# A change to a kernel

A Trainium2 kernel in raw Bass. Each change is traced through the code before it is run; then its result is given, and at the end why.

## The inputs

The reference program's inputs, by name, type and shape:

~~~text
L0_attn_x: float32 [16, 1024, 512]
L0_attn_Wq: float32 [512, 512]
L0_attn_bq: float32 [512]
L0_attn_Wk: float32 [512, 512]
L0_attn_bk: float32 [512]
L0_attn_Wv: float32 [512, 512]
L0_attn_bv: float32 [512]
L0_attn_Wo: float32 [512, 512]
L0_attn_bo: float32 [512]
L0_ffn_gate_w: float32 [8, 512]
L0_ffn_w1: float32 [8, 512, 512]
L0_ffn_b1: float32 [8, 512]
L0_ffn_w2: float32 [8, 512, 512]
L0_ffn_b2: float32 [8, 512]
~~~

## The kernel

This version passes the check below. Parts that the changes do not touch are left out, as marked.

~~~python
from contextlib import ExitStack
import numpy as np
import concourse.bass as bass
import concourse.mybir as mybir
F32 = mybir.dt.float32
F32R = mybir.dt.float32r
I32 = mybir.dt.int32
ALU = mybir.AluOpType
ACT = mybir.ActivationFunctionType
AXX = mybir.AxisListType.X
P = 128
# ... lines 12 to 17 stand in the diff
E = 8
EH = E // 2
DH = D // 2
HW = DH + EH
# ... lines 22 to 24 left out
CREDIT = 2
NBANK = 6
# ... lines 27 to 32 left out
HEADS_OF_PASSES = [(g, j) for a in range(2) for h in range(2) for g in (2 * a, 2 * a + 1) for j in (2 * h, 2 * h + 1)]
NUM_ROWS = [((2 * a + col // 2) * HPG + 2 * h + col % 2) * HD + e for h in range(2) for a in range(2)
            for col in range(HPG) for e in range(HD)]
def scores_of(c):
    return [("S", (c, j)) for j in range(HPG)]
# ... lines 38 to 60 left out
USES = ring_uses()
BANK = {u: n % NBANK for n, u in enumerate(USES)}
# ... lines 63 to 69 left out
def uses_of(parts):
    if parts == ("attn",):
        return ring_uses_alone()
    return [u for u in USES if u[0] != "SKIP" and part_of(*u) in parts]
def per_bank(parts):
# ... lines 75 to 82 stand in the diff
        return self.parts == ("attn",)
    def bank(self, u):
        return BANK_ALONE[u] if self.alone() else BANK[u]
    def lin(self, k, off, c=0):
        return self.i * (2 * k) + (k * off + c)
    def before(self, k):
        return self.base[k] if isinstance(self.i, int) else self.i * (2 * per_bank(ALL)[k]) + self.base[k]
    def use(self, u):
        k = self.bank(u)
        rank = sum(self.bank(v) == k for v in uses_of(self.parts)[:uses_of(self.parts).index(u)])
        n = self.base[k] + rank
        return n if isinstance(self.i, int) else self.i * (2 * per_bank(ALL)[k]) + n
    def claimed(self, u):
        return self.use(u) + CREDIT
    def freed(self, u):
        return self.use(u) + (1 + CREDIT)
    def filled(self, u):
        return self.use(u) + 1
def banks_of(*kinds):
    return sorted({BANK[u] for u in USES if u[0] in kinds})
class Sem:
    def __init__(self, handle, credit=0):
        self.handle, self.credit = handle, credit
    def at(self, n):
        n = n + self.credit
        assert not isinstance(n, int) or n > 0, "a wait that holds from the start"
        return n
CHOOSE_STEPS, SHIFTED, Z_LINKS = 19, 2, 6
def attention(nc, ctx, io, n_blocks, keepers, capacity):
    z_all, ident, ones, keep, any_kept = (keepers[n] for n in ("z_all", "ident", "ones", "keep", "any_kept"))
    x_t = io["x"].rearrange("(n p) d -> n p d", p=P)
# ... lines 114 to 120 stand in the diff
    def ps(name, shape):
        return ctx.enter_context(nc.psum_tensor(name, shape, F32))[:]
    def sem(name, credit=0):
        return Sem(ctx.enter_context(nc.semaphore(name)), credit)
# ... lines 125 to 133 left out
    q_div = sb("q_div", [P, 2, KD, BT])
    k_t = sb("k_t", [P, 2, KD, BT])
    k_sum = sb("k_sum", [P, KD, BT])
    k_carry = sb("k_carry", [P, KD])
    e_tmp = sb("e_tmp", [P, 2, BT])
# ... lines 139 to 145 stand in the diff
    res = sb("res", [P, 2, D])
    den = sb("den", [P, BT // 2])
# ... lines 148 to 154 stand in the diff
    head_cols = sb("head_cols", [P, 2, HD])
    spread = sb("spread", [P, 2, P], F32R)
    bias = sb("bias", [P, 2, KD])
# ... lines 158 to 176 left out
    count = sb("count", [P, 6, E])
    top_prob = sb("top_prob", [P, 8 * TPB])
    z_a = sb("z_a", [P, TPB, E])
    z_b = sb("z_b", [P, TPB, E])
    neg_half = sb("neg_half", [P, TPB])
# ... lines 182 to 188 stand in the diff
        return ap.to_broadcast([ap.shape[0], ap.shape[1], n])
    def repeat(ap, n):
        return ap.unsqueeze(1).to_broadcast([ap.shape[0], n, ap.shape[1]])
    stages = {"wk_t": k_t[:, 0], "wq_t": q_raw, "wv_t": v_tok, "wo_t": k_t[:, 1], "wo": q_div[:, 0]}
    split_of = {"wk_t": w_k, "wq_t": w_q, "wv_t": w_v, "wo_t": w_o}
    BY_COLUMNS = ("wk_t", "wq_t")
    SPLITS = [(name, g) for g in range(KD) for name in BY_COLUMNS] + [("wv_t", None), ("wo_t", None)]
    LOADS = SPLITS[:-2] + [("wo", None)] + SPLITS[-2:]
    w_load = {(name, g): sem(f"load_{name}{'' if g is None else g}") for name, g in LOADS}
    ready = {name: sem(f"ready_{name}") for name in split_of}
    col_load, row_load, ident_set, const_set = (sem("col_load"), sem("row_load"), sem("ident_set"),
# ... lines 200 to 206 stand in the diff
    gate_columns = {"wv_t": lambda ap: ap[:, :, :, DH:HW],
                    "wo_t": lambda ap: ap.rearrange("p k h w -> p (k h) w")[:, :, DH:HW]}
    def weights(name, g):
        stage, w = stages[name], split_of[name]
        if name in BY_COLUMNS:
            cols = slice(g * P, (g + 1) * P)
# ... lines 213 to 228 left out
    def split_high(act, name, g=None):
        act.wait_ge(w_load[name, g].handle, 16)
        stage, parts = weights(name, g)
        act.activation(parts[0], stage, ACT.Copy).then_inc(high_split.handle, 1)
    def split_low(dve, name, g=None):
        dve.wait_ge(high_split.handle, SPLITS.index((name, g)) + 1)
        stage, parts = weights(name, g)
# ... lines 236 to 249 left out
    def set_from_constants(dve):
        dve.wait_ge(const_set.handle, CONSTS)
        rows = row_of_group.rearrange("p (s h j) -> p s h j", s=2, h=2)
# ... lines 253 to 264 left out
        dve.tensor_copy(g_sum, num_ps[:, 1, 0:E]).then_inc(ready["wo_t"].handle, 1)
        dve.tensor_copy(g_bo, num_ps[:, 1, E:2 * E]).then_inc(ready["wo_t"].handle, 1)
# ... lines 267 to 274 left out
    def sum_columns(pe):
        pe.wait_ge(bias_set.handle, BIASES)
        pe.wait_ge(const_set.handle, CONSTS)
        for f in range(KD):
            mm = pe.matmul(num_ps[:, 1, 0:2 * E], ones, gates[:, f, :], start=f == 0, stop=f == KD - 1)
        mm.then_inc(gate_sums.handle, 1)
# ... lines 281 to 284 left out
        pool.affine_select(out=ident, in_=ident, compare_op=ALU.not_equal, fill=1.0, base=0,
                           pattern=[[-1, P]], channel_multiplier=1).then_inc(ident_set.handle, 1)
    def set_constants(pool):
        n = [2]
        def link(ins):
            ins.then_inc(const_set.handle, 1)
# ... lines 291 to 299 stand in the diff
        link(pool.affine_select(out=head_of_row, in_=head_of_row, compare_op=ALU.is_ge, fill=0.0, base=HD - 1,
                                pattern=[[HD, HPG]], channel_multiplier=-1))
        link(pool.memset(head_cols, 0.0))
# ... lines 303 to 308 left out
        for g in range(KD):
            link(pool.affine_select(out=row_of_group, in_=row_of_group, compare_op=ALU.not_equal, fill=1.0,
                                    base=-g * HD, pattern=[[-1, 2 * 2 * HPG]], channel_multiplier=1))
# ... lines 312 to 314 left out
    full = [sem(f"ring_full{k}") for k in range(NBANK)]
    free = [sem(f"ring_free{k}", CREDIT) for k in range(NBANK)]
    x_load = [sem(f"x_load{c}") for c in range(TPB)]
    xf_load, rows_out, rows_load = sem("xf_load"), sem("rows_out"), sem("rows_load")
    res_load = [sem(f"res_load{n}") for n in range(2)]
    stored = [sem(f"stored{n}", 16) for n in range(2)]
    x_stat, x_aggr, x_var, x_rstd, x_centred, x_normed = (sem("x_stat"), sem("x_aggr"), sem("x_var"),
                                                          sem("x_rstd"), sem("x_centred"), sem("x_normed"))
# ... lines 323 to 329 stand in the diff
    o_hi, o_lo, res_bias = sem("o_hi"), sem("o_lo", CREDIT), sem("res_bias")
    x1_stat, x1_aggr = sem("x1_stat", CREDIT), sem("x1_aggr")
    gx_link, gx_done, z_link, z_done = sem("gx_link"), sem("gx_done", CREDIT), sem("z_link"), sem("z_done", CREDIT)
    waited = {e.engine: sem(f"waited_{n}") for n, e in enumerate((nc.sync, nc.vector, nc.gpsimd))}
# ... lines 334 to 336 left out
    base_m1 = [int(k < TPB) for k in range(NBANK)]
    base_0 = [a + b for a, b in zip(base_m1, per_bank(("proj", "turn")))]
    def base_at(t):
        return [a + b * t for a, b in zip(base_0, per_bank(ALL))]
# ... lines 341 to 363 stand in the diff
    z_rstd, z_last = sem("z_rstd"), sem("z_last")
    scratch = (den, rden_high.bitcast(F32))
    PARTS = [(0, 8), (8, 16), (16, 24), (24, n_blocks - 3), (n_blocks - 3, n_blocks - 1), (n_blocks - 1, n_blocks)]
    def part_begun(t):
        return [m for m, (a, b) in enumerate(PARTS[:4]) if b == t]
# ... lines 369 to 374 left out
    def _(sp):
# ... lines 376 to 390 left out
        def spread_moments(st):
# ... lines 392 to 397 left out
            rows = moments_dram[a % 2].rearrange("(o p) c s -> o (p c s)", o=1).to_broadcast([P, P * TPB * 2])
            sp.dma_start(x_rows.rearrange("q p c s -> q (p c s)"), rows).then_inc(rows_load.handle, 16)
        def send_keys(b, c):
            if (b, c) not in KEY_TILES:
                return
            n = KEY_TILES.index((b, c))
            sp.wait_ge(keys_turned.handle, n + 1)
            if n > 1:
                sp.wait_ge(keys_in[n % 2].handle, 16 * HPG * (n // 2))
            sp.dma_start(keys_dram[n % 2], k_turned).then_inc(keys_out.handle, 16)
        def fetch_keys(b, c):
            if (b, c) not in KEY_TILES:
                return
            n = KEY_TILES.index((b, c))
# ... lines 412 to 418 stand in the diff
                             ).then_inc(keys_in[n % 2].handle, 16)
        def load_res(st, off, c):
            if not (off == 0 and c < 2 and isinstance(st.i, int)):
                sp.wait_ge(stored[c % 2].handle, stored[c % 2].at(st.lin(TPB // 2 * 16, off, c // 2 * 16)))
                sp.sem_inc(waited[sp.engine].handle, 1)
                sp.wait_ge(x1_stat.handle, x1_stat.at(st.lin(TPB, off, c - 1)))
# ... lines 425 to 427 left out
        def store(st, c):
            u = ("O", (c, 1))
            sp.wait_ge(free[st.bank(u)].handle, st.freed(u))
# ... lines 431 to 433 left out
        def body(st):
# ... lines 435 to 447 left out
            for c in range(TPB):
                last = c == TPB - 1
                nxt = (t + 1, 0) if last else (t, c + 1)
                if c == 0 and not st.alone():
# ... lines 452 to 455 left out
                    if st.has("turn"):
                        load_features(st)
                if c == 1 and not st.alone():
                    send_keys(t, 2)
                if not st.has("proj") and c:
# ... lines 461 to 472 stand in the diff
                    send_keys(t + 1, 0)
                    fetch_keys(t + 1, 0)
                if last and t == n_blocks - 2:
                    send_keys(t + 1, 1)
                    fetch_keys(t + 1, 1)
# ... lines 478 to 483 left out
        for s in stored:
            sp.wait_ge(s.handle, s.at(n_blocks * TPB // 2 * 16))
            sp.sem_inc(waited[sp.engine].handle, 1)
    @block.tensor
    def _(pe):
        def turn_first(c):
            pe.wait_ge(free[c].handle, free[c].at(0))
            pe.wait_ge(x_normed.handle, x_normed.at(c + 1))
            for k in range(KD):
                mm = pe.transpose(ring[:, c, k * P:(k + 1) * P], x_tok[:, c, k * P:(k + 1) * P], ident)
            mm.then_inc(full[c].handle, 1)
        def project(st, kind, g):
# ... lines 496 to 500 left out
            for k in range(KD):
                for a, b in ((0, 0), (0, 1), (1, 0)):
                    mm = pe.matmul(bank, w[a][:, k, g * P:(g + 1) * P], xt[b][:, k, :],
# ... lines 504 to 506 left out
        def two_halves(st, kind, c, rows, w):
            for h in range(2):
# ... lines 509 to 515 left out
                for k, a, b in terms:
                    if st.alone() and a == 1 and n == 2 * KD:
                        pe.wait_ge(o_lo.handle, o_lo.at(st.lin(TPB, st.off, c + 1)))
                    mm = pe.matmul(bank[:, 0:HW], rows[a](k), w[b][:, k, h, :],
# ... lines 520 to 522 left out
        def chunks(st, c, *places):
            for kind, j in chunks_of(c, *places):
                name = f"w{kind.lower()}_t"
                if name in BY_COLUMNS and not st.has("attn"):
                    pe.wait_ge(ready[name].handle, j + 1)
                elif j == 0 and not st.has("attn"):
                    pe.wait_ge(ready[name].handle, READY[name])
                if kind != "V":
                    project(st, kind, j)
                else:
                    two_halves(st, "V", j, [lambda k, h=h: xt[h][:, k, j * P:(j + 1) * P] for h in range(2)], w_v)
        def denominators(st):
# ... lines 535 to 537 left out
            pe.wait_ge(prod.handle, prod.at(st.lin(KD, st.off + 1, KD)))
            for g in range(KD):
                for s in range(2):
                    mm = pe.matmul(bank[g * HD:(g + 1) * HD, 0:BT // 2], head_cols[:, s],
                                   k_sum[:, g, s * BT // 2:(s + 1) * BT // 2], start=s == 0, stop=s == 1,
                                   tile_position=(0, g * HD))
            mm.then_inc(full[st.bank(u)].handle, 1)
        def spread_reciprocals(st):
            pe.wait_ge(rden_parts.handle, rden_parts.at(st.lin(1, st.off + 1, 1)))
            for g in range(KD):
                pe.wait_ge(free[BANK[("R", g)]].handle, st.claimed(("R", g)))
            for s in range(2):
                for g in range(KD):
                    k, rows = BANK[("R", g)], slice(g * HD, (g + 1) * HD)
                    mm = pe.matmul(ring[:, k, s * BT // 2:(s + 1) * BT // 2], spread[rows, s], rden[rows],
                                   start=True, stop=True, skip_group_check=True, tile_position=(g * HD, 0))
# ... lines 554 to 605 stand in the diff
                for c in range(TPB):
                    turn_first(c)
                return
            for c in range(TPB):
                last = c == TPB - 1
                if proj:
                    if c == 0 and not attn:
                        for k in range(TPB):
# ... lines 614 to 629 stand in the diff
                    sum_columns(pe)
                if c == 2 and proj:
                    denominators(st)
                if not last and attn:
                    scores(st, st.off, c + 1)
                if last and proj:
                    scores(st, st.off + 1, 0)
                if proj:
                    chunks(st, c, 2, 3)
# ... lines 639 to 649 stand in the diff
        run(pe, body)
        for m in range(len(PARTS)):
            pe.wait_ge(chosen.handle, chosen.at((m + 1) * CHOOSE_STEPS - 1))
            mm = pe.matmul(ring[:, 0, 0:E], ones, count[:, m], start=m == 0, stop=m == len(PARTS) - 1)
        mm.then_inc(counted.handle, 1)
    @block.scalar
    def _(act):
        def relu_exp(st, kind, g):
            u, m = (kind, g), kind == "K"
            act.wait_ge(full[st.bank(u)].handle, st.filled(u))
            bank = ring[:, st.bank(u)]
            if g:
                act.wait_ge(free[BANK[(kind, g - 1)]].handle, st.freed((kind, g - 1)))
            else:
                for k in banks_of(kind):
                    act.wait_ge(free[k].handle, free[k].at(st.before(k)))
# ... lines 666 to 669 left out
        def split_first_high(c):
            act.wait_ge(full[c].handle, full[c].at(1))
            act.activation(xt[0][:, :, c * P:(c + 1) * P], ring[:, c].rearrange("p (k t) -> p k t", k=KD),
                           ACT.Copy).then_inc(xt_hi.handle, 1)
        def split_x_high(st, c):
            act.wait_ge(full[BANK[("V", (c, 1))]].handle, st.filled(("V", (c, 1))))
# ... lines 676 to 684 stand in the diff
        def chunks(st, c, *places):
            for kind, j in chunks_of(c, *places):
                if kind != "V":
                    relu_exp(st, kind, j)
        def body(st):
            attn, proj, turns = (st.has(p) for p in ALL)
            if not attn and not proj:
                for c in range(TPB):
                    split_first_high(c)
# ... lines 694 to 699 stand in the diff
                if last and turns:
                    split_x_high(st, 0)
                    split_x_high(st, 1)
# ... lines 703 to 713 stand in the diff
                    act.wait_ge(full[st.bank(u)].handle, st.filled(u))
                    for m in part_begun(st.off - 1):
                        act.wait_ge(chosen.handle, (m + 1) * CHOOSE_STEPS)
# ... lines 717 to 723 stand in the diff
                if proj:
                    chunks(st, c, 2, 3)
                if last and turns:
# ... lines 727 to 730 left out
        def split_first():
            for name, g in SPLITS[1:2 * KD]:
                split_high(act, name, g)
            act.wait_ge(bias_set.handle, BIASES)
        load_biases(act)
        split_high(act, "wk_t", 0)
        run(act, body, split_first)
        exponential(act, 5)
    @block.vector
    def _(dve):
# ... lines 741 to 747 stand in the diff
            dve.wait_ge(full[st.bank(u)].handle, st.filled(u))
            bank = ring[:, st.bank(u)]
            dve.wait_ge(phi_exp.handle, phi_exp.at(st.lin(2 * KD, st.off + 1, phi_index(kind, g) + 1)))
            par = (st.off + 1) % 2
            out = k_t[:, par, g] if m else q_raw[:, g]
            dve.scalar_tensor_tensor(out, bank, bias[:, m, g:g + 1], e_tmp[:, m], ALU.add, ALU.max).then_inc(free[st.bank(u)].handle, 1)
        def key_sums(st, g):
            par = (st.off + 1) % 2
            out = k_t[:, par, g]
            n = st.lin(KD, st.off + 1, g + 1)
            dve.wait_ge(free[BANK[("K", g)]].handle, st.freed(("K", g)))
            start = 0.0 if par == 0 else k_carry[:, g:g + 1]
            dve.tensor_tensor_scan(k_sum[:, g], out, out, start, ALU.add, ALU.max).then_inc(k_scan.handle, 1)
# ... lines 761 to 770 left out
        def chunks(st, c, *places):
            for kind, j in chunks_of(c, *places):
                if kind == "V":
                    values(st, j)
                else:
                    phi(st, kind, j)
                if kind == "K":
                    key_sums(st, j)
        def turn_keys(b, c):
            if (b, c) not in KEY_TILES:
                return
            n = KEY_TILES.index((b, c))
            if n:
                dve.wait_ge(keys_out.handle, 16 * n)
            dve.transpose(k_turned.rearrange("p j (g b) -> p g j b", g=KD),
                          k_t[:, b % 2, :, c * P:(c + 1) * P].rearrange("p g (j a) -> p g j a", j=HPG)
                          ).then_inc(keys_turned.handle, 1)
# ... lines 788 to 798 left out
        def split_first_low(c):
            dve.wait_ge(xt_hi.handle, xt_hi.at(c + 1))
            t = slice(c * P, (c + 1) * P)
            dve.tensor_tensor(xt[1][:, :, t], ring[:, c].rearrange("p (k t) -> p k t", k=KD),
                              xt[0].bitcast(F32)[:, :, t], ALU.subtract).then_inc(free[c].handle, 1)
# ... lines 804 to 808 left out
        def moments(st, tiles):
            a = st.off + 2
            for c in tiles:
                dve.wait_ge(x_load[c].handle, x_load[c].at(st.lin(16, a, 16)))
                dve.bn_stats(stats[:, c], x_tok[:, c]).then_inc(x_stat.handle, 1)
            if tiles[0] == 0:
                dve.wait_ge(gx_done.handle, gx_done.at(st.lin(1, a - 1)))
            for c in tiles:
# ... lines 817 to 827 stand in the diff
        def residual(st, c):
            if c == 0:
                dve.wait_ge(z_done.handle, z_done.at(st.lin(1, st.off)))
            dve.wait_ge(res_bias.handle, res_bias.at(st.lin(TPB, st.off, c + 1)))
            for h in range(2):
                u = ("O", (c, h))
                dve.wait_ge(full[st.bank(u)].handle, st.filled(u))
                bank = ring[:, st.bank(u)]
                cols = slice(h * DH, (h + 1) * DH)
                dve.tensor_tensor(res[:, c % 2, cols], bank[:, 0:DH], res[:, c % 2, cols], ALU.add)
                dve.tensor_tensor(gate_o[:, c, h * EH:(h + 1) * EH], bank[:, DH:HW],
                                             g_bo[:, h * EH:(h + 1) * EH], ALU.add).then_inc(free[st.bank(u)].handle, 1)
        def residual_moments(st, c):
            dve.wait_ge(free[st.bank(("O", (c, 1)))].handle, st.freed(("O", (c, 1))))
            dve.bn_stats(stats1[:, c], res[:, c % 2]).then_inc(x1_stat.handle, 1)
            dve.wait_ge(x1_stat.handle, x1_stat.at(st.lin(TPB, st.off, c + 1)))
# ... lines 844 to 928 left out
        def body(st):
# ... lines 930 to 938 left out
            for c in range(TPB):
                last = c == TPB - 1
# ... lines 941 to 943 left out
                if c < 2 and attn and proj:
                    turn_keys(st.off, c + 1)
                if last and proj:
                    divide(st)
# ... lines 948 to 960 stand in the diff
                if c == 2 and proj:
# ... lines 962 to 977 stand in the diff
                    turn_keys(st.off + 1, 1)
                if c == 2 and proj:
                    dve.wait_ge(rden_hi.handle, rden_hi.at(st.lin(1, st.off + 1, 1)))
                    dve.scalar_tensor_tensor(rden, rden_high.bitcast(F32), lo_rows, den,
                                             ALU.mult, ALU.add).then_inc(rden_parts.handle, 1)
# ... lines 983 to 989 left out
                if proj:
                    chunks(st, c, 2, 3)
                if last and turns:
                    split_x_low(st, 3)
                if last and not attn:
                    split_low(dve, "wo_t")
# ... lines 996 to 1003 stand in the diff
                    for m in part_begun(st.off - 1):
                        choose(m, range(6, 13))
                if last and proj:
# ... lines 1007 to 1027 left out
    def _(pool):
# ... lines 1029 to 1048 left out
        def linked(s, st, off, per):
            n = [0]
            def link(ins):
                n[0] += 1
                ins.then_inc(s.handle, 1)
                pool.wait_ge(s.handle, s.at(st.lin(per, off, n[0])))
            return link
        def gate_in(st):
            b = (st.off + 1) % 2
            link = linked(gx_link, st, st.off + 1, 3)
# ... lines 1059 to 1070 left out
        def logits(st):
            b = st.off % 2
            link = linked(z_link, st, st.off, Z_LINKS)
# ... lines 1074 to 1090 left out
        def chunks(st, c, *places):
            for use in chunks_of(c, *places):
                if use in PRODUCTS:
                    products(st, use[1])
        def body(st):
# ... lines 1096 to 1099 left out
            for c in range(TPB):
                last = c == TPB - 1
# ... lines 1102 to 1125 left out
def experts(nc, io, n_blocks, keepers):
    wts, keep, any_kept, moments, ident = (keepers[n] for n in ("z_all", "keep", "any_kept", "moments", "ident"))
    out_b = io["out"].rearrange("(n c p) d -> n p c d", c=TPB, p=P)
    with ExitStack() as ctx:
        def sb(name, shape, dt=F32):
            return ctx.enter_context(nc.sbuf_tensor(name, shape, dt))[:]
        def sem(name, credit=0):
            return Sem(ctx.enter_context(nc.semaphore(name)), credit)
# ... lines 1134 to 1144 left out
        pt = ctx.enter_context(nc.psum_tensor("e_pt", [P, TPB, 512], F32))[:]
        ph = ctx.enter_context(nc.psum_tensor("e_ph", [P, 2, 512], F32))[:]
        py = ctx.enter_context(nc.psum_tensor("e_py", [P, 2, 512], F32))[:]
# ... lines 1148 to 1168 left out
        def _(sp):
            def body(i):
                sp.wait_ge(out_store.handle, out_store.at(i * 16))
                sp.sem_inc(passed[sp.engine].handle, 1)
                sp.dma_start(acc, out_b[i, :, :, :]).then_inc(x1_load.handle, 16)
                def load(n, uses, e, idx):
                    sp.wait_ge(y_added.handle, y_added.at((idx - 1) * TPB))
                    sp.sem_inc(passed[sp.engine].handle, 1)
                    for dst, src in ((w1[:, n], io["w1_t"]), (w2[:, n], io["w2_t"])):
                        sp.dma_start(dst, src[e, :, :].rearrange("(k p) d -> p k d", p=P)
                                     ).then_inc(w_load[n].handle, 16)
                    with nc.allow_non_contiguous_dma("a column of biases"):
                        sp.dma_start(b1[:, n], io["b1"][e, :].rearrange("(k p) -> p k", p=P)
                                     ).then_inc(w_load[n].handle, 16)
                    sp.dma_start(b2[:, n], io["b2"][bass.ds(e, 1), :].to_broadcast([P, D])
                                 ).then_inc(w_load[n].handle, 16)
                over_experts(sp, i, load)
                sp.wait_ge(y_added.handle, y_added.at((i + 1) * (E * TPB)))
                sp.sem_inc(passed[sp.engine].handle, 1)
                sp.dma_start(out_b[i, :, :, :], acc).then_inc(out_store.handle, 16)
# ... lines 1189 to 1194 left out
        def _(dve):
            def body(i):
                tiles = bass.ds(i * TPB, TPB)
                dve.wait_ge(x1_load.handle, x1_load.at((i + 1) * 16))
                dve.sem_inc(passed[dve.engine].handle, 1)
                dve.tensor_copy(mom, moments[:, tiles, :]).then_inc(copied.handle, 1)
                dve.tensor_tensor(wt, wts[:, tiles, :], keep.unsqueeze(1).to_broadcast([P, TPB, E]),
                                               ALU.mult).then_inc(copied.handle, 1)
                dve.wait_ge(copied.handle, copied.at((i + 1) * 2))
                dve.sem_inc(passed[dve.engine].handle, 1)
                for c in range(TPB):
                    dve.tensor_scalar(norm[:, c], acc[:, c], mom[:, c, 0:1], mom[:, c, 1:2],
                                                   ALU.subtract, ALU.mult).then_inc(normed.handle, 1)
                def add(n, uses, e, idx):
                    for c in range(TPB):
                        m = idx * TPB + c
                        dve.wait_ge(y_full.handle, y_full.at(m + 1))
                        dve.sem_inc(passed[dve.engine].handle, 1)
                        dve.wait_ge(y_added.handle, y_added.at(m))
                        dve.sem_inc(passed[dve.engine].handle, 1)
                        dve.tensor_tensor(y_b, py[:, c % 2], b2[:, n], ALU.add).then_inc(y_bias.handle, 1)
                        dve.wait_ge(y_bias.handle, y_bias.at(m + 1))
                        dve.sem_inc(passed[dve.engine].handle, 1)
                        dve.scalar_tensor_tensor(acc[:, c], y_b, wt[:, c, bass.ds(e, 1)], acc[:, c],
                                                               ALU.mult, ALU.add).then_inc(y_added.handle, 1)
                over_experts(dve, i, add)
# ... lines 1221 to 1223 left out
        def _(pe):
            def body(i):
                for c in range(TPB):
# ... lines 1227 to 1229 left out
                    for k in range(KD):
                        mm = pe.transpose(pt[:, c, k * P:(k + 1) * P], norm[:, c, k * P:(k + 1) * P], ident)
                    mm.then_inc(turned.handle, 1)
                def expert(n, uses, e, idx):
                    for g in range(KD):
# ... lines 1235 to 1238 left out
                        for k in range(KD):
                            mm = pe.matmul(ph[:, g % 2], w1[:, n, k, g * P:(g + 1) * P], xt[:, k],
# ... lines 1241 to 1253 left out
            def body(i):
                for c in range(TPB):
                    act.wait_ge(turned.handle, turned.at(i * TPB + c + 1))
                    act.activation(xt[:, :, c * P:(c + 1) * P],
                                                    pt[:, c].rearrange("p (k t) -> p k t", k=KD), ACT.Copy).then_inc(turned_out.handle, 1)
                def hidden(n, uses, e, idx):
                    for g in range(KD):
                        act.wait_ge(h_full.handle, h_full.at(idx * KD + g + 1))
                        act.activation(hid[:, g], ph[:, g % 2], ACT.Silu, bias=b1[:, n, g:g + 1]).then_inc(h_out.handle, 1)
                over_experts(act, i, hidden)
# ... lines 1264 to 1268 left out
        def sb(name, shape, dt=F32):
            return keep.enter_context(nc.sbuf_tensor(name, shape, dt))[:]
# ... lines 1271 to 1297 left out
~~~

## The check

Each version is built for the chip and then run in the instruction-level simulator with its race detector on. The run must end, and the outputs must be finite and agree with the reference within bounds. A version can fail by a data race, a semaphore race, a deadlock, NaN or inf, wrong values, a read of memory that it has not written, or a refusal by the build. The simulator fills memory that was never written with NaN and refuses most reads of bytes that still belong to an earlier tile.

## Change 1, to the kernel above

~~~diff
--- before.py
+++ after.py
@@ -12,6 +12,7 @@
 HEADS, HD = 16, 32
 D = HEADS * HD
 KD = D // P
+HT = P // 2
 HPG = P // HD
 TPB = 4
 BT = TPB * P
@@ -75,8 +76,8 @@
     return [sum(BANK[u] == k for u in uses_of(parts)) for k in range(NBANK)]
 ALL = ("attn", "proj", "turn")
 class Step:
-    def __init__(self, i, off, parts, base):
-        self.i, self.off, self.parts, self.base = i, off, parts, base
+    def __init__(self, i, off, parts, base, prev=None):
+        self.i, self.off, self.parts, self.base, self.prev = i, off, parts, base, prev
     def has(self, part):
         return part in self.parts
     def alone(self):
@@ -114,7 +115,7 @@
     x_feat = io["x_t"].rearrange("(k p) t -> p k t", p=P)
     moments_dram = nc.dram_tensor("moments_rows", (2, P, TPB, 2), F32, kind="Internal").ap()
     keys_dram = nc.dram_tensor("keys_turned", (2, P, TPB, P), F32, kind="Internal").ap()
-    KEY_TILES = [(b, c) for b in range(n_blocks) for c in range(TPB) if b % 2 == 0 or c < TPB - 1]
+    KEY_TILES = [(b, c) for b in range(n_blocks) for c in range(TPB)]
     out_t = io["out"].rearrange("(n p) d -> n p d", p=P)
     def sb(name, shape, dt=F32):
         return ctx.enter_context(nc.sbuf_tensor(name, shape, dt))[:]
@@ -139,7 +140,7 @@
     v_tok = sb("v_tok", [P, TPB, D])
     k_turned = sb("k_turned", [P, HPG, P])
     k_tok = sb("k_tok", [P, 2, HPG, KD, HD])
-    s_mask = sb("s_mask", [P, HPG, KD, P])
+    s_mask = sb("s_mask", [P, HPG, KD, HT])
     kv_diag = sb("kv_diag", [P, KD, P])
     kv_sum = sb("kv_sum", [P, KD, HD])
     o_t = [sb(f"o_{h}", [P, KD, P], F32R) for h in ("hi", "lo")]
@@ -148,7 +149,8 @@
     rden_high = sb("rden_high", [P, BT // 2], F32R)
     rden = sb("rden", [P, BT // 2], F32R)
     lo_rows = sb("lo_rows", [P, 1])
-    causal = sb("causal", [P, P])
+    causal = sb("causal", [P, HT])
+    apart_kept = sb("apart_kept", [P, 2, P])
     head_of_row = sb("head_of_row", [P, HPG])
     row_of_group = sb("row_of_group", [P, 2 * 2 * HPG])
     lo_half = sb("lo_half", [P, 2])
@@ -182,7 +184,8 @@
     ring = ps("ring", [P, NBANK, 512])
     num_ps = ps("num_ps", [P, 2, 512])
     num = num_ps[:, :, 0:2 * P]
-    kv_ps = num_ps[:, 0, 2 * P:2 * P + KD * HD]
+    kv_ps = [num_ps[:, n, 2 * P:2 * P + KD * HD] for n in range(2)]
+    apart = num_ps[:, :, 3 * P:4 * P]
     o_wide = [o.rearrange("p (h g) t -> p h (g t)", h=2) for o in o_t]
     def over(ap, n):
         ap = ap if len(ap.shape) == 3 else ap.unsqueeze(2)
@@ -200,7 +203,7 @@
                                                 sem("const_set"))
     bias_set, high_split, gate_sums, gate_split = (sem("bias_set"), sem("high_split"), sem("gate_sums"),
                                                    sem("gate_split"))
-    COLS, ROWS, BIASES, CONSTS = 4 * 16, 2 * 16, 3, 19 + E
+    COLS, ROWS, BIASES, CONSTS = 4 * 16, 2 * 16, 3, 21 + E
     READY = {"wv_t": 2, "wo_t": 4}
     def halves(ap):
         return ap.rearrange("p k h w -> p (k h) w")[:, :, 0:DH]
@@ -291,9 +294,13 @@
             n[0] += 1
             pool.wait_ge(const_set.handle, n[0])
         link(pool.memset(ones, 1.0))
-        link(pool.memset(causal, 1.0))
-        link(pool.affine_select(out=causal, in_=causal, compare_op=ALU.is_ge, fill=0.0, base=0,
+        square = s_mask.rearrange("p j g t -> p (j g t)")[:, 0:P]
+        link(pool.memset(square, 1.0))
+        link(pool.affine_select(out=square, in_=square, compare_op=ALU.is_ge, fill=0.0, base=0,
                                 pattern=[[1, P]], channel_multiplier=-1))
+        for s in range(2):
+            half = slice(s * HT, (s + 1) * HT)
+            link(pool.tensor_copy(causal[half], square[half, half]))
         link(pool.memset(head_of_row, 1.0))
         link(pool.affine_select(out=head_of_row, in_=head_of_row, compare_op=ALU.is_ge, fill=0.0, base=0,
                                 pattern=[[-HD, HPG]], channel_multiplier=1))
@@ -323,7 +330,7 @@
     xt_hi, xt_lo, phi_relu, phi_exp = sem("xt_hi"), sem("xt_lo"), sem("phi_relu"), sem("phi_exp")
     k_scan, k_carried, prod = sem("k_scan"), sem("k_carried"), sem("prod")
     den_rec, rden_hi, rden_parts = sem("den_rec"), sem("rden_hi"), sem("rden_parts")
-    summed = sem("summed")
+    kv_added, summed, moved, joined = sem("kv_added"), sem("summed"), sem("moved"), sem("joined")
     keys_turned, keys_out = sem("keys_turned"), sem("keys_out")
     keys_in = [sem(f"keys_in{n}") for n in range(2)]
     kv_summed, kv_kept = sem("kv_summed"), sem("kv_kept")
@@ -341,23 +348,32 @@
     def run(eng, body, after_first=lambda: None):
         body(Step(0, -2, ("turn",), [0] * NBANK))
         after_first()
-        body(Step(0, -1, ("proj", "turn"), base_m1))
+        st = Step(0, -1, ("proj", "turn"), base_m1)
+        body(st)
         for t in range(n_blocks - 2):
-            body(Step(0, t, ALL, base_at(t)))
+            st = Step(0, t, ALL, base_at(t), st)
+            body(st)
         t = n_blocks - 2
-        body(Step(0, t, ("attn", "proj"), base_at(t)))
-        body(Step(0, t + 1, ("attn",), [a + b for a, b in zip(base_at(t), per_bank(("attn", "proj")))]))
-    def kv_before(st, c, each=1):
-        par = st.off % 2
-        per = 2 * TPB - 1
-        return st.i * (per * each) + (st.off // 2 * per + TPB * par + c) * each
-    def first_tile(st, c):
-        return st.off % 2 == 0 and c == 0
-    def last_tile(st, c):
-        return st.off % 2 == 1 and c == TPB - 1
-    def num_at(g, j):
+        st = Step(0, t, ("attn", "proj"), base_at(t), st)
+        body(st)
+        body(Step(0, t + 1, ("attn",), [a + b for a, b in zip(base_at(t), per_bank(("attn", "proj")))], st))
+    def kv_before(off, c, s):
+        return off // 2 * (4 * TPB - 1) + 2 * (TPB * (off % 2) + c) + s
+    def first_of_pair(off, c, s):
+        return off % 2 == 0 and c == 0 and s == 0
+    def last_of_pair(off, c, s):
+        return off % 2 == 1 and c == TPB - 1 and s == 1
+    def tile_after(off, c):
+        return (off, c + 1) if c < TPB - 1 else (off + 1, 0)
+    def starts_late(off, c):
+        return off == 0 and c == 0
+    def num_at(g, j, s):
         rows = (2 * (g % 2) + j % 2) * HD
-        return num_ps[rows:rows + HD, j // 2, g // 2 * P:(g // 2 + 1) * P], rows
+        first = g // 2 * P + s * HT
+        return num_ps[rows:rows + HD, j // 2, first:first + HT], rows
+    def apart_at(g, j, s):
+        rows = (2 * (g % 2) + j % 2) * HD
+        return apart[rows:rows + HD, s, g // 2 * HT:(g // 2 + 1) * HT], rows
     def phi_index(kind, g):
         return PHIS.index((kind, g))
     chosen, exp_done, counted = sem("chosen"), sem("exp_done"), sem("counted")
@@ -412,7 +428,7 @@
             sp.wait_ge(keys_out.handle, 16 * (n + 1))
             if n > 1:
                 before, tile = KEY_TILES[n - 2]
-                sp.wait_ge(summed.handle, TPB * before + tile + 1)
+                sp.wait_ge(summed.handle, 2 * (TPB * before + tile + 1))
             heads = keys_dram[n % 2].rearrange("(i a) j x -> j a i x", i=HPG)
             for j in range(HPG):
                 sp.dma_start(k_tok[j * HD:(j + 1) * HD, n % 2].rearrange("a i g b -> a i (g b)"), heads[j]
@@ -461,12 +477,12 @@
                     store(st, c - 1)
                 if not last or st.has("proj"):
                     load_res(st, *nxt)
-                if c == 0 and st.alone():
-                    send_keys(t, 2)
-                    fetch_keys(t, 2)
+                if c < 2 and st.alone():
+                    send_keys(t, c + 2)
+                    fetch_keys(t, c + 2)
                 if c == 1 and not st.alone():
                     fetch_keys(t, 2)
-                if c == 2:
+                if c == 2 and st.has("proj"):
                     send_keys(t, 3)
                     fetch_keys(t, 3)
                 if last and st.has("proj"):
@@ -554,52 +570,79 @@
                     if s == 1:
                         mm.then_inc(full[k].handle, 1)
         def scores(st, off, c):
-            par, t = off % 2, slice(c * P, (c + 1) * P)
+            par = off % 2
             for u in scores_of(c):
                 pe.wait_ge(free[st.bank(u)].handle, st.claimed(u))
             for g in range(KD):
                 if c == 0:
                     pe.wait_ge(free[BANK[("R", g)]].handle, st.freed(("R", g)))
-                for j, u in enumerate(scores_of(c)):
-                    rows = slice(j * HD, (j + 1) * HD)
-                    mm = pe.matmul(ring[:, st.bank(u), g * P:(g + 1) * P], k_t[rows, par, g, t], q_div[rows, par, g, t],
-                                   start=True, stop=True, skip_group_check=True, tile_position=(j * HD, 0))
-                    if g == KD - 1:
-                        mm.then_inc(full[st.bank(u)].handle, 1)
-        def from_state(st, c):
-            pe.wait_ge(o_lo.handle, o_lo.at(st.lin(TPB, st.off, c)))
-            if first_tile(st, c):
+                for s in range(2):
+                    t = slice(c * P + s * HT, c * P + (s + 1) * HT)
+                    for j, u in enumerate(scores_of(c)):
+                        rows = slice(j * HD, (j + 1) * HD)
+                        mm = pe.matmul(ring[s * HT:(s + 1) * HT, st.bank(u), g * HT:(g + 1) * HT],
+                                       k_t[rows, par, g, t], q_div[rows, par, g, t], start=True, stop=True,
+                                       skip_group_check=True, tile_position=(j * HD, s * HT))
+                        if g == KD - 1:
+                            mm.then_inc(full[st.bank(u)].handle, 1)
+        def from_state(off, c, s):
+            n = kv_before(off, c, s)
+            if first_of_pair(off, c, s):
                 return
-            pe.wait_ge(kv_kept.handle, kv_kept.at(kv_before(st, c, HPG)))
+            pe.wait_ge(kv_kept.handle, kv_kept.at(HPG * n))
+            begins = (0, 1) if s == 0 else (1,) if first_of_pair(off, c, 0) else ()
             for g, j in HEADS_OF_PASSES:
-                rows = slice(j // 2 * 2 * HD, (j // 2 + 1) * 2 * HD)
-                out, col = num_at(g, j)
-                pe.matmul(out, kv_diag[rows, g, j * HD:(j + 1) * HD],
-                          q_div[rows, st.off % 2, g, c * P:(c + 1) * P],
-                          start=g < 2, stop=False, skip_group_check=True, tile_position=(j // 2 * 2 * HD, col))
+                r = j // 2
+                rows, t = slice(r * HT, (r + 1) * HT), slice(c * P + s * HT, c * P + (s + 1) * HT)
+                out, col = num_at(g, j, s)
+                pe.matmul(out, kv_diag[rows, g, j * HD:(j + 1) * HD], q_div[rows, off % 2, g, t],
+                          start=r in begins and g < 2, stop=r != s, skip_group_check=True, tile_position=(r * HT, col))
+        def add_state(off, c, s):
+            if last_of_pair(off, c, s):
+                return
+            n = KEY_TILES.index((off, c))
+            pe.wait_ge(keys_in[n % 2].handle, 16 * HPG * (n // 2 + 1))
+            rows = slice(s * HT, (s + 1) * HT)
+            for g in range(KD):
+                for j in range(HPG):
+                    cols = slice((g * HPG + j) * HD, (g * HPG + j + 1) * HD)
+                    mm = pe.matmul(kv_ps[s][j * HD:(j + 1) * HD, g * HD:(g + 1) * HD], k_tok[rows, n % 2, j, g],
+                                   v_tok[rows, c, cols], start=first_of_pair(off, c, s) and g == 0, stop=True,
+                                   skip_group_check=True, tile_position=(s * HT, j * HD))
+            if s == 0:
+                mm.then_inc(kv_added.handle, 1)
         def from_tile(st, c):
             for u in scores_of(c):
                 if c:
                     pe.wait_ge(free[st.bank(u)].handle, st.freed(u))
                 else:
                     pe.wait_ge(free[BANK[u]].handle, st.before(BANK[u]) + CREDIT)
-            for g, j in HEADS_OF_PASSES:
-                head = (g * HPG + j) * HD
-                out, col = num_at(g, j)
-                mm = pe.matmul(out, v_tok[:, c, head:head + HD], s_mask[:, j, g], start=first_tile(st, c) and g < 2,
-                               stop=g >= 2, skip_group_check=True, tile_position=(0, col))
-            mm.then_inc(summed.handle, 1)
-        def add_state(st, c):
-            if last_tile(st, c):
-                return
-            n = KEY_TILES.index((st.off, c))
-            pe.wait_ge(keys_in[n % 2].handle, 16 * HPG * (n // 2 + 1))
-            for g in range(KD):
-                for j in range(HPG):
-                    cols = slice((g * HPG + j) * HD, (g * HPG + j + 1) * HD)
-                    pe.matmul(kv_ps[j * HD:(j + 1) * HD, g * HD:(g + 1) * HD], k_tok[:, n % 2, j, g], v_tok[:, c, cols],
-                                   start=first_tile(st, c) and g == 0, stop=g == KD - 1, skip_group_check=True,
-                                   tile_position=(0, j * HD))
+            for four in range(0, HEADS, HPG):
+                for s in range(2):
+                    rows = slice(s * HT, (s + 1) * HT)
+                    for g, j in HEADS_OF_PASSES[four:four + HPG]:
+                        head = (g * HPG + j) * HD
+                        out, col = num_at(g, j, s) if j // 2 == s else apart_at(g, j, s)
+                        mm = pe.matmul(out, v_tok[rows, c, head:head + HD], s_mask[rows, j, g], start=False, stop=True,
+                                       skip_group_check=True, tile_position=(s * HT, col))
+                    if four == HEADS - HPG:
+                        mm.then_inc(summed.handle, 1)
+        def early_half(st, off, c):
+            pe.wait_ge(o_lo.handle, o_lo.at(TPB * off + c))
+            if c == 0:
+                before = st if off > st.off else st.prev
+                for h in range(2):
+                    u = ("V", (0, h))
+                    pe.wait_ge(free[BANK[u]].handle, before.freed(u))
+            from_state(off, c, 0)
+            add_state(off, c, 0)
+        def late_half(st, c):
+            if c == 0:
+                for k in banks_of("V"):
+                    pe.wait_ge(free[k].handle, free[k].at(st.before(k)))
+            from_state(st.off, c, 1)
+            add_state(st.off, c, 1)
+            from_tile(st, c)
         def body(st):
             attn, proj, turns = (st.has(p) for p in ALL)
             if not attn and not proj:
@@ -614,16 +657,14 @@
                             pe.wait_ge(free[k].handle, free[k].at(1))
                     elif c == 0:
                         pe.wait_ge(xt_lo.handle, xt_lo.at(TPB * (st.off + 1)))
-                    chunks(st, c, 0, 1)
+                    chunks(st, c, 0)
+                    if attn and starts_late(st.off, c):
+                        early_half(st, st.off, c)
+                    chunks(st, c, 1)
                 if attn:
                     if c == 0 and st.off == 0:
                         pe.wait_ge(ready["wo_t"].handle, READY["wo_t"])
-                    if c == 0:
-                        for k in banks_of("V"):
-                            pe.wait_ge(free[k].handle, free[k].at(st.before(k)))
-                    from_state(st, c)
-                    add_state(st, c)
-                    from_tile(st, c)
+                    late_half(st, c)
                 if c == 1 and not attn:
                     sum_gates(pe, (0, 1))
                 if c == 2 and not attn:
@@ -639,11 +680,15 @@
                 if c == 1 and not attn:
                     sum_gates(pe, (2, 3))
                 if attn:
+                    if st.alone() and not last:
+                        early_half(st, st.off, c + 1)
                     if st.alone():
                         pe.wait_ge(o_hi.handle, o_hi.at(st.lin(TPB, st.off, c + 1)))
                     else:
                         pe.wait_ge(o_lo.handle, o_lo.at(st.lin(TPB, st.off, c + 1)))
                     two_halves(st, "O", c, [lambda k, h=h: o_t[h][:, k, :] for h in range(2)], w_o)
+                    if not st.alone():
+                        early_half(st, *tile_after(st.off, c))
                 if c == 2 and proj:
                     spread_reciprocals(st)
         pe.wait_ge(ident_set.handle, 1)
@@ -676,9 +721,9 @@
             act.wait_ge(x_normed.handle, x_normed.at(TPB * (st.off + 2) + c + 1))
             t = slice(c * P, (c + 1) * P)
             act.activation(xt[0][:, :, t], x_in[:, :, t], ACT.Copy).then_inc(xt_hi.handle, 1)
-        def keep_state(st, c):
-            if not last_tile(st, c):
-                act.wait_ge(kv_summed.handle, kv_summed.at(kv_before(st, c) + 1))
+        def keep_state(off, c, s):
+            if not last_of_pair(off, c, s):
+                act.wait_ge(kv_summed.handle, kv_summed.at(kv_before(off, c, s) + 1))
                 for j in range(HPG):
                     rows = slice(j * HD, (j + 1) * HD)
                     act.activation(kv_diag[rows, :, rows], kv_sum[rows], ACT.Copy).then_inc(kv_kept.handle, 1)
@@ -694,6 +739,8 @@
                 return
             for c in range(TPB):
                 last = c == TPB - 1
+                if attn and not starts_late(st.off, c):
+                    keep_state(st.off, c, 0)
                 if c == 0 and proj:
                     for m in part_begun(st.off - 1):
                         exponential(act, m)
@@ -703,11 +750,16 @@
                 if c == 1 and not attn:
                     split_high(act, "wv_t")
                 if proj:
-                    chunks(st, c, 0, 1)
+                    chunks(st, c, 0)
+                    if attn and starts_late(st.off, c):
+                        keep_state(st.off, c, 0)
+                    chunks(st, c, 1)
                 if c == 1 and st.alone():
                     exponential(act, 4)
                 if attn:
-                    act.wait_ge(summed.handle, summed.at(st.lin(TPB, st.off, c + 1)))
+                    act.wait_ge(summed.handle, summed.at(2 * st.lin(TPB, st.off, c + 1)))
+                    act.activation(apart_kept, apart, ACT.Copy).then_inc(moved.handle, 1)
+                    act.wait_ge(joined.handle, joined.at(st.lin(TPB, st.off, c + 1)))
                     act.activation(o_wide[0], num, ACT.Copy).then_inc(o_hi.handle, 1)
                 if c == 2 and proj:
                     u = ("DEN", 0)
@@ -717,7 +769,7 @@
                     act.activation(den, ring[:, st.bank(u), 0:BT // 2], ACT.Copy,
                                    bias=DEN_EPS).then_inc(free[st.bank(u)].handle, 1)
                 if attn:
-                    keep_state(st, c)
+                    keep_state(st.off, c, 1)
                 if c == 2 and proj:
                     act.wait_ge(den_rec.handle, den_rec.at(st.lin(1, st.off + 1, 1)))
                     act.activation(rden_high, den, ACT.Copy).then_inc(rden_hi.handle, 1)
@@ -741,7 +793,7 @@
         def mask_scores(st, c):
             for j, u in enumerate(scores_of(c)):
                 dve.wait_ge(full[st.bank(u)].handle, st.filled(u))
-                dve.tensor_tensor(s_mask[:, j], ring[:, st.bank(u)].rearrange("p (g t) -> p g t", g=KD),
+                dve.tensor_tensor(s_mask[:, j], ring[:, st.bank(u), 0:KD * HT].rearrange("p (g t) -> p g t", g=KD),
                                   repeat(causal, KD), ALU.mult).then_inc(free[st.bank(u)].handle, 1)
         def phi(st, kind, g):
             u, m = (kind, g), kind == "K"
@@ -817,11 +869,20 @@
                 dve.wait_ge(x_stat.handle, x_stat.at(st.lin(TPB, a, c + 1)))
                 dve.sem_inc(waited[dve.engine].handle, 1)
                 dve.bn_aggr(mv0[:, a % 2, c], stats[:, c]).then_inc(x_aggr.handle, 1)
-        def sum_state(st, c):
-            if last_tile(st, c):
+        def join_halves(st, c):
+            dve.wait_ge(moved.handle, moved.at(st.lin(TPB, st.off, c + 1)))
+            flat = num_ps.rearrange("p n f -> p (n f)")[:, HT:HT + 2 * (2 * P * 2 - HT)]
+            sums = flat.rearrange("p (n f) -> p n f", n=2)[:, :, 0:2 * P].rearrange(
+                "p n (g t) -> p n g t", t=P)[:, :, :, 0:HT]
+            rest = apart_kept.rearrange("p n (g t) -> p n g t", t=HT)[:, ::-1]
+            dve.tensor_tensor(sums, sums, rest, ALU.add).then_inc(joined.handle, 1)
+        def sum_state(off, c, s):
+            if last_of_pair(off, c, s):
                 return
-            new = kv_ps.rearrange("p (g e) -> p g e", g=KD)
-            if first_tile(st, c):
+            if s == 0:
+                dve.wait_ge(kv_added.handle, kv_added.at(TPB * off + c + 1))
+            new = kv_ps[s].rearrange("p (g e) -> p g e", g=KD)
+            if first_of_pair(off, c, s):
                 dve.tensor_copy(kv_sum, new).then_inc(kv_summed.handle, 1)
             else:
                 dve.tensor_tensor(kv_sum, new, kv_sum, ALU.add).then_inc(kv_summed.handle, 1)
@@ -948,13 +1009,16 @@
                 if last and attn and proj:
                     residual_moments(st, 2)
                 if proj:
-                    chunks(st, c, 0, 1)
+                    chunks(st, c, 0)
+                    if attn and starts_late(st.off, c):
+                        sum_state(st.off, c, 0)
+                    chunks(st, c, 1)
                 if c == 0 and not attn:
                     moments(st, range(TPB))
                 if last and turns:
                     split_x_low(st, 0)
                     split_x_low(st, 1)
-                if c == 2 and attn:
+                if c == 2 and attn and proj:
                     turn_keys(st.off, 3)
                 if last and proj:
                     turn_keys(st.off + 1, 0)
@@ -962,16 +1026,18 @@
                     for m in part_begun(st.off - 1):
                         choose(m, range(17, CHOOSE_STEPS))
                 if attn:
+                    dve.wait_ge(summed.handle, summed.at(2 * st.lin(TPB, st.off, c + 1)))
+                    sum_state(st.off, c, 1)
+                    join_halves(st, c)
                     dve.wait_ge(o_hi.handle, o_hi.at(st.lin(TPB, st.off, c + 1)))
                     dve.tensor_tensor(o_wide[1], num, o_wide[0].bitcast(F32), ALU.subtract).then_inc(o_lo.handle, 1)
-                    sum_state(st, c)
                 if c == 2 and proj:
                     dve.wait_ge(free[BANK[("DEN", 0)]].handle, st.freed(("DEN", 0)))
                     dve.reciprocal(den, den).then_inc(den_rec.handle, 1)
                 if not last and attn:
                     mask_scores(st, c + 1)
-                if c == 0 and st.alone():
-                    turn_keys(st.off, 2)
+                if c < 2 and st.alone():
+                    turn_keys(st.off, c + 2)
                 if last and proj:
                     mask_scores(st, 0)
                 if last and st.off == n_blocks - 2:
@@ -996,8 +1062,12 @@
                     set_gates(dve)
                 if st.alone() and last:
                     choose(4, range(13, 17))
+                if st.alone() and not last:
+                    sum_state(st.off, c + 1, 0)
                 if attn:
                     residual(st, c)
+                    if proj:
+                        sum_state(*tile_after(st.off, c), 0)
                     if c != 2 or not proj:
                         residual_moments(st, c)
                 if c == 0 and proj:
~~~

### Trace

1. Hunks in order.
- `HT` is 64; `Step` gains `prev`; `KEY_TILES` now holds all tiles.
- `s_mask` becomes [P,4,4,64], `causal` [P,64], and `apart_kept` [P,2,P] is new.
- `kv_ps` becomes two regions, columns 256:384 of banks 0 and 1 of `num_ps`; `apart` is columns 384:512 of both.
- `CONSTS` rises by 2; the mask is built in `square`, which lies in `s_mask`, and its two diagonal blocks are copied.
- Semaphores `kv_added`, `moved`, `joined` are added.
- `run` passes `prev`; `kv_before`, `first_of_pair`, `last_of_pair`, `num_at`, `apart_at` take a half `s`.
- SP moves keys on changed conditions and waits for doubled `summed`.
- PE: `scores`, `from_state`, `add_state`, `from_tile` work by halves; `early_half` and `late_half` are added.
- ACT: `keep_state` per half, a copy of `apart`, a wait on `joined`.
- DVE: narrower `mask_scores`, `join_halves`, `sum_state` per half, moved `turn_keys`.

2. Does the constant count agree? Before: one memset and one select for `causal`. Now: one memset, one select, two copies. That is two more, and `CONSTS` goes from 19+E to 21+E. The copy for s=1 reads `square[64:128, 64:128]` into partitions 64:128, so partitions match. `link` waits after each instruction, so the source is complete.

3. Layout of `num_ps`. Numerator columns are 0:256, state 256:384, apart 384:512, in each 512-column bank. Nothing overlaps. The gate sums of `sum_columns` use bank 1 columns 0:16 and are finished before `ready["wo_t"]` lets the attention matmuls of the first tile's late half begin. The early half of tile (0,0) returns from `from_state` and writes only bank 0 state columns.

4. Can two row tiles write one bank? `from_state` uses row tile r = j//2 and bank j//2. `add_state` uses row tile s and `kv_ps[s]`, bank s. In `from_tile`, row tile s writes `num_at` only where j//2 == s, hence bank s, and otherwise `apart_at`, whose bank index is s. `scores` has row tile j and one ring bank per j. Each row tile keeps its own bank.

5. Written bits for an ordinary tile. `from_state(…,0)` has `begins = (0, 1)`, so g<2 starts in every quadrant of both banks. The PSUM page of the Trainium skill says such a start clears a whole bank for the written quadrants. The later matmuls, s=1 and state columns included, find clear bits and overwrite once; matching `from_tile` terms then accumulate. Sound.

6. Written bits and bytes for tile (0,0). `first_of_pair(0,0,0)` is true, so `from_state(0,0,0)` returns with no write. `add_state(0,0,0)` starts at g=0 for j=0..3, clearing bank 0 bits in all quadrants. `from_state(0,0,1)` needs `HPG * 1` increments of `kv_kept`, and `begins` is (1,), clearing bank 1. It writes `num_at(g,j,1)`: columns 64:128 and 192:256 of both banks. The bits work out; the bytes need listing.

7. `from_tile` for (0,0), first group g=0,1, j=0,1.
- s=0: j//2 == 0, so `num_at(g,j,0)`, bank 0, columns 0:64.
- s=1: `apart_at(g,j,1)`, bank 1, columns 384:448.

Second group, j=2,3:
- s=0: j//2 = 1, not 0, so `apart_at(g,j,0)`, bank 0, columns 384:448.
- s=1: `num_at(g,j,1)`, bank 1, columns 64:128.

Groups with g=2,3 do the same at 128:192, 448:512 and 192:256. Who writes bank 1, columns 0:64 and 128:192? No `from_tile` term does; on an ordinary tile only `from_state(…,0)` does, and here it returned.

8. Does anything read those columns? `flat` starts at 64 and has 896 elements. Split by two, its halves start at flat columns 64 and 512. The first 256 of each, grouped by 128 and cut to 64, give bank 0 columns 64:128 and 192:256, and bank 1 columns 0:64 and 128:192. Then `dve.tensor_tensor(sums, sums, rest, ALU.add)` reads all of them. `rest` reversed over n pairs bank 1's sums with bank 0's `apart`, which is the right pairing of head and half. But for tile (0,0) the bank 1 operand has no producer. `join_halves` has no branch on `first_of_pair`. The old `from_tile` wrote every numerator column itself, with `start` on the first tile, and that full write is gone.

9. What lies there? The printed setup writer of bank 1 touches only columns 0:16. Columns 16:64 and 128:192 have no printed writer, so the fill is NaN; NaN plus a finite value is NaN. If that read is not refused, it is then copied by `act.activation(o_wide[0], num, ACT.Copy)`, multiplied by `w_o`, and reaches `res`. The left-out lines of the gate sums are not visible; even if they left finite bytes, tile (2,0) would add the joined numerator of tile (1,3), since `first_of_pair(2,0,0)` returns again.

10. Other engines around the new reads. After `summed`, ACT runs `act.activation(apart_kept, apart, …)` over banks 0 and 1, while DVE, behind the same wait, runs `sum_state(st.off, c, 1)`, reading `kv_ps[1]` in bank 1. Nothing orders the two. The Trainium skill's PSUM page counts two engines reading one bank and quadrant together as a collision. Formerly `sum_state` stood behind `o_hi`. Whether the race detector reports this read against a read is not settled here.

11. Early state half. PE increments `kv_added` on the last s=0 state matmul; DVE waits for 4*off+c+1, which counts one per tile with none skipped, as s=0 is never `last_of_pair`. `kv_before` gives 15 per pair, matching 16 halves less one. PE's next write to these banks waits for `kv_kept`, which follows `kv_summed`. Ordered.

12. Deadlock over keys? Tile (t,3) is turned at c=2, fetched after `summed` reaches that of tile 1, and used at the end of c=2. In the last block tile 2 is turned and fetched at c=0 and tile 3 at c=1, each before its `early_half`. For (t+1,0), turn and fetch fall in the last trip, before PE's `early_half(st, t+1, 0)`. No cycle shows in the printed lines.

13. Forecast. The addition in `join_halves` consumes bank 1 columns that the first tile never produces, on every schedule. The ACT and DVE reads of bank 1 are a second fault, possible rather than certain in how it is reported. The certain one ranks first: NaN should enter the numerator at tile (0,0) and spread into the output. A report worded as an unwritten read, or wrong finite values from stale sums, is the nearest alternative.

Verdict before the run: it produces NaN or inf (chance of passing: 5 in 100).

### Result

The version failed with a data race.

~~~text
PsumBankConflict: PSUM bank conflict (core 0): DVE READ(ring) and the earlier PE WRITE(ring) both use PSUM bank 2, partitions 64-95, and nothing orders them: the earlier instruction is PE instruction #249 and engine DVE is only synchronized with PE instructions through #245.
Prior Instruction I-3010 :  PE Matmult out=[dt.float32@ring_set+197824:[[3072, 64], [1, 64]]] in=[dt.float32@q_div_set+1600:[[4096, 32], [1, 64]], dt.float32@k_t_set+1600:[[4096, 32], [1, 64]]] start_tensor_calc=True stop_tensor_calc=True tile_size=(32, 64) tile_position=(0, 64)  update:S[ring_full2]++1
Current Instruction I-35308 : DVE TensorTensor wait:S[ring_full2]>=3 out=[dt.float32@s_mask_set:[[1024, 128], [1, 256]]] in=[dt.float32@ring_set+1024:[[3072, 128], [1, 256]], dt.float32@causal_set:[[64, 128], [0, 4], [1, 64]]] op=AluOpType.mult  update:S[ring_free2]++1
~~~

## Trying a fix

DVE reads bank 2 while PE #249 may still write partitions 64-95; DVE is ordered only through #245. The `k_t` offset 1600 = 3*512 + 64 gives `g` 3, `s` 1. Change 1 put `s` around the `j` loop in `scores`, but `if g == KD - 1` stayed, so each bank gets two `ring_full2` increments per use. The wait for 3 is met by the `s` 0 matmul, four instructions before #249. A repair must signal once, after the second half, since `filled` counts uses. `summed` also counts halves, but its waits are doubled. Two further faults are mended: step 8's unwritten bank 1 columns, copied from `apart_kept` on a pair's first tile, and step 10's colliding bank 1 reads, ordered by `moved`.

~~~diff
--- before.py
+++ after.py
@@ -584,5 +584,5 @@
                                        k_t[rows, par, g, t], q_div[rows, par, g, t], start=True, stop=True,
                                        skip_group_check=True, tile_position=(j * HD, s * HT))
-                        if g == KD - 1:
+                        if g == KD - 1 and s == 1:
                             mm.then_inc(full[st.bank(u)].handle, 1)
         def from_state(off, c, s):
@@ -876,5 +876,9 @@
                 "p n (g t) -> p n g t", t=P)[:, :, :, 0:HT]
             rest = apart_kept.rearrange("p n (g t) -> p n g t", t=HT)[:, ::-1]
-            dve.tensor_tensor(sums, sums, rest, ALU.add).then_inc(joined.handle, 1)
+            if first_of_pair(st.off, c, 0):
+                dve.tensor_tensor(sums[:, 0], sums[:, 0], rest[:, 0], ALU.add)
+                dve.tensor_copy(sums[:, 1], rest[:, 1]).then_inc(joined.handle, 1)
+            else:
+                dve.tensor_tensor(sums, sums, rest, ALU.add).then_inc(joined.handle, 1)
         def sum_state(off, c, s):
             if last_of_pair(off, c, s):
@@ -1027,5 +1031,5 @@
                         choose(m, range(17, CHOOSE_STEPS))
                 if attn:
-                    dve.wait_ge(summed.handle, summed.at(2 * st.lin(TPB, st.off, c + 1)))
+                    dve.wait_ge(moved.handle, moved.at(st.lin(TPB, st.off, c + 1)))
                     sum_state(st.off, c, 1)
                     join_halves(st, c)
~~~

One `full` increment per use matches `filled`, and it follows both halves. On a pair's first tile the bank 1 sums now come from `apart_kept` alone, so nothing unwritten or stale is read, and `joined` still rises once per tile. `moved` follows `summed` through ACT, so no cycle arises. The remaining risk is a hidden conflict with a left-out user of `num_ps` bank 0 before the first early half. Passing is somewhat likelier than not. Chance of passing: 62 in 100.

The patched version failed with a data race.

~~~text
PsumBankConflict: PSUM bank conflict (core 0): PE WRITE(num_ps) and the earlier DVE READ(num_ps) both use PSUM bank 6, partitions 0-31, and nothing orders them: the earlier instruction is DVE instruction #90 and engine PE is only synchronized with DVE instructions through #88. Two engines may not access one 2048-byte PSUM bank within the same 32-partition quadrant at the same time, reads included and whether or not their bytes overlap (here partitions 0-127 on DVE and 0-31 on PE): the bank is one single-ported RAM per partition and the hardware does not arbitrate. On trn2 the NEFF runs to completion and NRT reports TRAINIUM_NC_ERROR_TYPE_PSUM_COLLISION (NRT_EXEC_COMPLETED_WITH_ERR, code 1004), a colliding read can return corrupted data and a colliding Activation or DVE write is mostly dropped; measured for every pairing of a PE write, an Activation read or write and a DVE read or write in one block, clean across quadrants and across banks. Order the two with a semaphore wait, or put them on different banks. (neuron-cc's scheduler fences such pairs, in a pass concourse does not run; T
~~~

### A second try, on top of the first

The `scores` race is gone; a fault it hid now shows, the `num_ps` bank 0 risk in the first forecast. With six ring banks, bank 6 is bank 0 of `num_ps`. The 32-partition PE write fits `add_state(0, 0, 0)` with `j` 0. Change 1 runs it from `early_half` between chunks 0 and 1, while the wait for `ready["wo_t"]` still stands before `late_half`. DVE #90, reading partitions 0-127 and beyond the #88 PE has waited for, is likely a gate read that the four increments in `READY` cover; its line is left out. The message is cut at its end. Step 3 leaned on that wait for the late half only. The repair moves it before the first early write; later writes follow in PE order.

~~~diff
--- before.py
+++ after.py
@@ -660,9 +660,8 @@
                     chunks(st, c, 0)
                     if attn and starts_late(st.off, c):
+                        pe.wait_ge(ready["wo_t"].handle, READY["wo_t"])
                         early_half(st, st.off, c)
                     chunks(st, c, 1)
                 if attn:
-                    if c == 0 and st.off == 0:
-                        pe.wait_ge(ready["wo_t"].handle, READY["wo_t"])
                     late_half(st, c)
                 if c == 1 and not attn:
~~~

The moved wait holds the first `num_ps` bank 0 write of tile (0,0) until the gate reads have signalled, and every later PE write follows it. `starts_late` names the same trip as the old condition, so the wait still runs once. The gate work appears to belong to the pass before, so no cycle is expected. The risk is a left-out reader outside the four increments, or a later conflict not yet reached. Chance of passing: 76 in 100.

The patched version passed the check.

The run confirms that the three mended orders and the copy suffice together; the `scores` hunk ran only together with the hunks for steps 8 and 10, while the moved wait was the whole of the second patch, so that patch alone removed the second report. The patched version was not run on a chip. In the first try, `ring_full2` is the semaphore of bank 2 alone; each other score bank got its two increments on its own `full` semaphore. That #90 is a gate read remains a guess at left-out lines. The patch cures both reported faults.

## Why change 1 failed

The rule that decides the first fault is the code's own: `filled` is `return self.use(u) + 1`, one increment per use, so it has to sit on the bank's last matmul or a later one. Before the change each `j` had one score matmul per `g`, and `if g == KD - 1:` picked the last one. With the added test it does so again, and the TensorE page of the Trainium skill says that matmuls complete in program order. On a chip the failing version could collide, and DVE could read the second half too early.

The second fault falls under the PSUM rule that two engines may not access one bank and quadrant at once. Formerly `add_state` stood behind the `ready["wo_t"]` wait in PE order, and that protected its first write.

The trace in hindsight. Step 1 only listed `scores`, and step 4 checked its row tiles against banks. Neither counted `mm.then_inc(full[st.bank(u)].handle, 1)`; one signal per use was assumed. Step 11 counted `kv_added` and the `kv_before` total, but not `full`.

Steps 6 to 9 found what looks like a real hole in the printed lines: bank 1 columns that tile (0,0) does not write. The patched version closes it with the `first_of_pair` branch in `join_halves`. What the hole alone would have produced was not run. It could only come later, because `mask_scores` for that tile precedes its numerator, so step 13 was wrong to rank it first.

Step 10's unordered ACT and DVE reads of bank 1 are ordered in the patched version by the wait for `moved`; no run reported them.

Step 3 let the first early half's bank 0 write precede `ready["wo_t"]`, resting on the gate sums being in bank 1. The second run reported an unordered PE write and DVE read in bank 0, and moving that wait ahead of the early half removed the report.

To carry over. When a loop is added around matmuls that signal a semaphore, count the increments per use against the number that the waits expect, and check that the last increment a wait counts comes no earlier than the last write that the wait has to cover. When a write moves earlier, check that each wait which protected it still comes first, or that another one gives the same order.
